# A change to a kernel

A Trainium2 kernel in Tile for eight cores. Each change is traced through the code before it is run; then its result is given, and at the end why.

## The inputs

From the reference program:

~~~python
kernel_name = 'mk_decoder_preln_d1_seqx_r8_586054'
~~~

The reference program's inputs, by name, type and shape, before any split over the cores:

~~~text
x: bfloat16 [1, 1024, 128]
ctx_1024: bfloat16 [1, 6404, 128]
L0_attn_W_dq: bfloat16 [128, 32]
L0_attn_W_uq: bfloat16 [32, 128]
L0_attn_W_dkv: bfloat16 [128, 32]
L0_attn_W_uk: bfloat16 [32, 128]
L0_attn_W_uv: bfloat16 [32, 128]
L0_attn_W_o: bfloat16 [128, 128]
L0_xattn_Wq: bfloat16 [128, 16, 8]
L0_xattn_Wk: bfloat16 [128, 16, 8]
L0_xattn_Wv: bfloat16 [128, 16, 8]
L0_xattn_Wo: bfloat16 [16, 8, 128]
L0_ffn_w_gate: bfloat16 [384, 128]
L0_ffn_w_up: bfloat16 [384, 128]
L0_ffn_w_down: bfloat16 [128, 384]
~~~

## The kernel

This version passes the check below. Parts that the changes do not touch are left out, as marked.

~~~python
import math
import ml_dtypes
import numpy as np
import concourse.bass as bass
from concourse import mybir
F32 = mybir.dt.float32
BF16 = mybir.dt.bfloat16
ALU = mybir.AluOpType
ACTF = mybir.ActivationFunctionType
AX = mybir.AxisListType
NEG = -1.0e30
MAGIC = 1.5 * 2.0**23
def input_shard_spec():
    return {}
def _const_tables():
    p = np.arange(128)
    ident = np.eye(128, dtype=np.float32)
    cent = np.eye(128, dtype=np.float32) - 1.0 / 128.0
    delta32 = np.zeros((128, 2, 4, 16), np.float32)
    e16 = np.zeros((128, 4, 16), np.float32)
    for r in range(128):
        delta32[r, (r % 32) // 16, :, r % 16] = 1.0
        if r % 32 < 16:
            e16[r, :, r % 32] = 1.0
    bd = np.zeros((128, 4), np.float32)
    bd[p, (p // 8) % 4] = 1.0
    ones_row = np.zeros((128, 128), np.float32)
    ones_row[::32, :] = 1.0
    vsel = np.zeros((128, 8), np.float32)
    for r in range(128):
        for g in range(8):
# ... lines 32 to 35 left out
    )
    core = np.zeros((8, 128, 384), np.float32)
    for c in range(8):
        i32 = (p % 32)[:, None]
# ... lines 40 to 45 left out
def kernel(tc, ins, outs):
    nc = tc.nc
    V, A, T, G = nc.vector, nc.scalar, nc.tensor, nc.gpsimd
# ... lines 49 to 57 left out
    PE_DVE = {mybir.EngineType.PE, mybir.EngineType.DVE}
    PAD = {mybir.EngineType.PE, mybir.EngineType.Activation, mybir.EngineType.DVE}
    groups = [list(range(8))]
    PC = 3 * 128 + 3 * 8 * 17
    def sync_after(inst, target):
        tc.add_manual_dep(
            inst.ins,
            target.ins.name,
            mybir.DependencyInfo(mybir.DependencyClass.Sync, mybir.DependencyReason.DATA),
            reason="pair the row tiles",
        )
    with contextlib.ExitStack() as es:
        cp = es.enter_context(tc.sbuf_pool(name="const", bufs=1))
        wp = es.enter_context(tc.sbuf_pool(name="work", bufs=1))
        pp = es.enter_context(tc.sbuf_pool(name="ptile", bufs=6))
        tp2 = es.enter_context(tc.sbuf_pool(name="ctile", bufs=1))
        sp = es.enter_context(tc.psum_pool(name="ps", bufs=3))
        mp = es.enter_context(tc.psum_pool(name="pm", bufs=1))
        A.preload_act_table_set("natural_log_exp_and_others")
        def ps2(dtype=F32, n=1024):
            return sp.tile([128, n], dtype, tag="S", name="S")
        def pm(dtype=F32, n=512):
            return mp.tile([128, n], dtype, tag="M", name="M")
        xr = x.rearrange("(j p) d -> p j d", p=128)
        xt = cp.tile([128, 8, 128], BF16, name="xt")
        nc.sync.dma_start(out=xt[:, 0:4, :], in_=xr[:, 0:4, :])
        xm = cp.tile([128, 128], BF16, name="xm")
        nc.sync.dma_start(
            out=xm[:].rearrange("p (a d) -> p a d", a=1),
            in_=x.rearrange("(i c) d -> i c d", c=8)[:, bass.ds(pid, 1), :],
        )
        tab = cp.tile([128, tab_np.shape[1]], BF16, name="tab")
        nc.scalar.dma_start(out=tab[:, 0:256], in_=tab_d[:, 0:256])
        wd = cp.tile([128, 64], BF16, name="wd")
        nc.scalar.dma_start(out=wd[:, 0:32], in_=ins["L0_attn_W_dq"][:, :])
        nc.scalar.dma_start(out=wd[:, 32:64], in_=ins["L0_attn_W_dkv"][:, :])
        wu = cp.tile([64, 3, 128], BF16, name="wu")
        for k, nm in enumerate(("L0_attn_W_uq", "L0_attn_W_uk", "L0_attn_W_uv")):
            G.dma_start(
                out=wu[:, k, :], in_=ins[nm][:, :].unsqueeze(0).broadcast_to([2, 32, 128])
            )
        ctx_o = cp.tile([128, 8, 128], BF16, name="ctx_o")
        nc.sync.dma_start(
            out=ctx_o[:, 0:6, :].rearrange("p (a c) d -> p a (c d)", a=1),
            in_=ctx[0:6144, :].rearrange("(r p c) d -> p r (c d)", r=8, p=128)[:, bass.ds(pid, 1), :],
        )
        wk = cp.tile([128, 128], BF16, name="wk")
        wv = cp.tile([128, 128], BF16, name="wv")
        nc.sync.dma_start(out=ctx_o[:, 6:8, :], in_=ctx[6144:6400, :].rearrange("(p c) d -> p c d", p=128))
        G.dma_start(out=wk[:], in_=ins["L0_xattn_Wk"].rearrange("d n h -> d (n h)"))
        G.dma_start(out=wv[:], in_=ins["L0_xattn_Wv"].rearrange("d n h -> d (n h)"))
        nc.sync.dma_start(out=xt[:, 4:8, :], in_=xr[:, 4:8, :])
        cm = cp.tile([128, 384], BF16, name="cm")
        nc.sync.dma_start(
            out=cm[:].rearrange("p (a k) -> p a k", a=1),
            in_=core_d[:].rearrange("c p k -> p c k")[:, bass.ds(pid, 1), :],
        )
        nc.sync.dma_start(out=tab[:, 256:], in_=tab_d[:, 256:])
        cf = cp.tile([128, f32_np.shape[1]], F32, name="cf")
        nc.sync.dma_start(out=cf[:], in_=f32_d[:])
        wq = cp.tile([128, 128], BF16, name="wq")
        wo_s = cp.tile([128, 128], BF16, name="wo_s")
        wo_x = cp.tile([128, 128], BF16, name="wo_x")
        ctx_l = cp.tile([4, 128], BF16, name="ctx_l")
        nc.sync.dma_start(out=ctx_l[:], in_=ctx[6400:6404, :])
        nc.sync.dma_start(out=wo_s[:], in_=ins["L0_attn_W_o"][:, :])
        nc.sync.dma_start(out=wq[:], in_=ins["L0_xattn_Wq"].rearrange("d n h -> d (n h)"))
        nc.sync.dma_start(out=wo_x[:], in_=ins["L0_xattn_Wo"].rearrange("n h d -> (n h) d"))
        wg = cp.tile([128, 3, 128], BF16, name="wg")
        nc.sync.dma_start(out=wg[:], in_=ins["L0_ffn_w_gate"].rearrange("(t p) d -> p t d", p=128))
        wup = cp.tile([128, 3, 128], BF16, name="wup")
        nc.sync.dma_start(out=wup[:], in_=ins["L0_ffn_w_up"].rearrange("(t p) d -> p t d", p=128))
        wdn = cp.tile([128, 384], BF16, name="wdn")
        nc.sync.dma_start(out=wdn[:], in_=ins["L0_ffn_w_down"][:, :])
        ident = tab[:, 0:128]
        cent = tab[:, 128:256]
        delta32 = tab[:, 256:384]
        e16 = tab[:, 384:448]
        ones_row = tab[:, 452:580]
        vsel = tab[:, 580:588]
        identf = cf[:, 0:128]
        neg32 = cm[:, 0:256]
        negt = cm[:, 256:384]
        oall = mp.tile([128, 512], F32, tag="O", name="oall")
        wuq4 = cp.tile([64, 4, 4, 4, 8], BF16, name="wuq4")
        L = cp.tile([128, 4, 128], BF16, name="L")
        aT_s = cp.tile([128, 128], BF16, name="aT_s")
        aT_x = cp.tile([128, 128], BF16, name="aT_x")
        wq4 = cp.tile([128, 4, 4, 4, 8], BF16, name="wq4")
        v_self = cp.tile([128, 8, 8, 32], BF16, name="v_self")
        kv_o = cp.tile([128, 2, PC], BF16, name="kv_o")
        kv_c = cp.tile([128, 2 * 128 + 2 * 8 * 17], BF16, name="kv_c")
        kv_all = [cp.tile([128, 8, PC], BF16, name=f"kv_all{k}") for k in range(2)]
        slots = [cp.tile([1, 8, k], F32, name=f"slot{n}") for n, k in enumerate((1, 2, 1, 1))]
        every = cp.tile([128, 8, 128], BF16, name="every")
        ones1 = cp.tile([1, 128], F32, name="ones1")
        inv1 = cp.tile([1, 128], F32, name="inv1")
        floors = cp.tile([1, 4], F32, name="floors")
        warm = cp.tile([128, 1], F32, name="warm")
        pars = [cp.tile([128, k], F32, name=f"par{n}") for n, k in enumerate((1, 2, 1, 1))]
        v_l = cp.tile([128, 8, 32], BF16, name="v_l")
        k_l = cp.tile([128, 32], BF16, name="k_l")
        cl = cp.tile([128, 4, 32], BF16, name="cl")
        qx = cp.tile([128, 2, 256], BF16, name="qx")
        qa = cp.tile([128, 512], BF16, name="qa")
        kmx = cp.tile([128, 6], BF16, name="kmx")
        kmb = cp.tile([128, 4], BF16, name="kmb")
        bnd = cp.tile([128, 2], F32, name="bnd")
        q_st = cp.tile([128, 256], BF16, name="q_st")
        m_st = cp.tile([128, 256], BF16, name="m_st")
        kv_st = cp.tile([128, 2, PC], BF16, name="kv_st")
        mxp = cp.tile([128, 4, 18], F32, name="mxp")
        mxx = cp.tile([128, 4], F32, name="mxx")
        unsafe = cp.tile([1, 1], mybir.dt.int32, name="unsafe")
        cc = es.enter_context(
            tc.collective(
                replica_groups=groups,
                shared_outs=[k[:] for k in kv_all] + [s[:] for s in slots] + [every[:]],
                sems=7,
            )
        )
        pad = es.enter_context(contextlib.ExitStack())
        pad.enter_context(tc.manual_schedule(engines=PAD))
        V.memset(wuq4[:], 0.0)
        V.memset(L[:], 0.0)
        V.memset(aT_s[:], 0.0)
        V.memset(aT_x[:], 0.0)
        V.memset(wq4[:], 0.0)
        V.memset(cl[:], 0.0)
        V.memset(v_l[:], 0.0)
        G.memset(kmb[:], 0.0)
        V.memset(oall[:], 0.0)
        kv_ov = kv_o[:, :, 384:].rearrange("p u (c g k) -> p u c g k", c=3, g=8)
        kv_cv = kv_c[:, 256:].rearrange("p (c g k) -> p c g k", c=2, g=8)
        G.memset(kv_o[:, :, 384:], 1.0)
        G.memset(kv_c[:, 256:], 1.0)
        G.memset(v_self[:], 0.0)
        G.memset(v_self[:, :, :, 16:17], 1.0)
        G.memset(ones1[:], 1.0)
        G.memset(inv1[:], 1.0 / 32767.0)
        G.memset(floors[:], 1e-12)
        G.memset(floors[:, 2:3], 65536.0e-12)
        G.memset(warm[:], 0.0)
        G.partition_all_reduce(warm[:], warm[:], 128, bass.bass_isa.ReduceOp.absmax)
        lnb = cp.tile([128, 2], F32, name="lnb")
        V.memset(lnb[:, 0:1], 1e-5)
        V.memset(lnb[:, 1:2], math.log(8.0**-0.5))
        def ln_stats(tiles, name, scaled=False):
            n = len(tiles)
            st = wp.tile([128, n, 6], F32, name=name + "_st")
            mv = wp.tile([128, n, 2], F32, name=name + "_mv")
            for k, t_ in enumerate(tiles):
                V.bn_stats(out=st[:, k, :], in_=t_)
            for k in range(n):
                V.bn_aggr(out=mv[:, k, :], in_=st[:, k, :])
            r = wp.tile([128, n], F32, name=name + "_r")
            l = wp.tile([128, n], F32, name=name + "_l")
            A.activation(out=l[:], in_=mv[:, :, 1], func=ACTF.Ln, bias=lnb[:, 0:1])
            m = n - 1 if scaled else n
            A.activation(out=r[:, 0:m], in_=l[:, 0:m], func=ACTF.Exp, scale=-0.5)
            if scaled:
                A.activation(out=r[:, m:n], in_=l[:, m:n], func=ACTF.Exp, scale=-0.5, bias=lnb[:, 1:2])
            return mv, r
        xT = wp.tile([128, 9, 128], BF16, name="xT")
        cs = wp.tile([128, 9, 32], F32, name="cs")
        cb = wp.tile([128, 9, 64], BF16, name="cb")
        cT = wp.tile([64, 9, 128], BF16, name="cT")
        kh = wp.tile([128, 1024], BF16, name="kh")
        kl = wp.tile([128, 1024], BF16, name="kl")
        qh = wp.tile([128, 512], BF16, name="qh")
        ql = wp.tile([128, 512], BF16, name="ql")
        wc = wp.tile([128, 2, 64], BF16, name="wc")
        SL = ((0, 5), (5, 9))
        SRC = (
            [xt[:, j, :] for j in range(4)] + [xm[:]],
            [xt[:, j, :] for j in range(4, 8)],
        )
        rst = {}
        def q_stats(half):
            rst[half] = ln_stats(SRC[half], f"ln1{half}", half == 0)[1]
        def q_xT(half):
            s0, s1 = SL[half]
            n = s1 - s0
            pt = ps2(BF16, 2048)
            for k in range(n):
                T.transpose(out=pt[:, 128 * k : 128 * k + 128], in_=SRC[half][k], identity=ident)
            A.copy(out=xT[:, s0:s1, :].rearrange("p j t -> p (j t)"), in_=pt[:, 0 : 128 * n])
        def q_c(half):
            s0, s1 = SL[half]
            pc = ps2()
            for k in range(s1 - s0):
                wsl = slice(0, 32) if s0 + k == 4 else slice(32, 64)
                o_ = pc[:, 32 * k : 32 * k + 32]
                T.matmul(out=o_, lhsT=xT[:, s0 + k, :], rhs=wc[:, 0, wsl], start=True, stop=False)
                T.matmul(out=o_, lhsT=xT[:, s0 + k, :], rhs=wc[:, 1, wsl], start=False, stop=True)
            return pc
        def q_cs(half, pc):
            s0, s1 = SL[half]
            n = s1 - s0
            V.tensor_tensor(
                out=cs[:, s0:s1, :],
                in0=pc[:, 0 : 32 * n].rearrange("p (j k) -> p j k", j=n),
                in1=rst[half][:].unsqueeze(2).broadcast_to([128, n, 32]),
                op=ALU.mult,
            )
            V.tensor_copy(out=cb[:, s0:s1, 0:32], in_=cs[:, s0:s1, :])
            V.tensor_tensor(
                out=cb[:, s0:s1, 32:64], in0=cs[:, s0:s1, :], in1=cb[:, s0:s1, 0:32], op=ALU.subtract
            )
        def q_cT(half):
            s0, s1 = SL[half]
            n = s1 - s0
            pt = ps2(BF16, 2048)
            for k in range(n):
                T.transpose(out=pt[0:64, 128 * k : 128 * k + 128], in_=cb[:, s0 + k, :], identity=ident)
            A.copy(out=cT[:, s0:s1, :].rearrange("p j t -> p (j t)"), in_=pt[0:64, 0 : 128 * n])
        def q_kq(half):
            t0 = 0 if half == 0 else 5
            pq = pm()
            for r in range(4):
                T.matmul(
                    out=pq[:, 0:256].rearrange("p (b r i) -> p r b i", b=4, r=4)[:, r, :, :],
                    lhsT=wuq4[:, r, :, :, :].rearrange("p a b c -> p (a b c)"),
                    rhs=cT[:, 4, 64 * half : 64 * half + 64].rearrange("p (b i) -> p b i", i=16),
                    start=True,
                    stop=True,
                )
            pk = ps2()
            T.matmul(
                out=pk[:, 0:512],
                lhsT=wu[:, 1, :],
                rhs=cT[:, t0 : t0 + 4, :].rearrange("p j t -> p (j t)"),
                start=True,
                stop=True,
            )
            return pq, pk
        def q_kq_copy(half, pq, pk):
            ks = slice(512 * half, 512 * half + 512)
            qs = slice(256 * half, 256 * half + 256)
            A.copy(out=kh[:, ks], in_=pk[:, 0:512])
            V.tensor_copy(out=qh[:, qs], in_=pq[:, 0:256])
            V.tensor_tensor(out=ql[:, qs], in0=pq[:, 0:256], in1=qh[:, qs], op=ALU.subtract)
            V.tensor_tensor(out=kl[:, ks], in0=pk[:, 0:512], in1=kh[:, ks], op=ALU.subtract)
        def q_v(half):
            t0 = 0 if half == 0 else 5
            pv = pm()
            for k in range(4):
                T.matmul(
                    out=pv[:, 128 * k : 128 * k + 128], lhsT=cT[:, t0 + k, :], rhs=wu[:, 2, :], start=True, stop=True
                )
            return pv
        def q_vcopy(half, pv, copy=A.copy):
            copy(
                out=v_self[:, 4 * half : 4 * half + 4, :, 0:16],
                in_=pv[:, 0:512].rearrange("p (j g k) -> p j g k", j=4, g=8),
            )
        mx = wp.tile([128, 2, 4, 4], F32, name="mx")
        mrow = wp.tile([128, 512], BF16, name="mrow")
        deferred = []
        def max_gen(a, u, hps=(0, 1)):
# ... lines 318 to 320 left out
            band = k0 + kn == nk
            pss = {hp: ps2() for hp in hps}
            hgs = [hg for hg in range(4) if hg // 2 in hps]
            qc = slice(128 * a, 128 * a + 128)
            def view(t):
                return t[:].rearrange("p (b k) -> p b k", b=2)[:, :, 0:kn]
            def reduce(hp, src=None):
                return V.tensor_reduce(
                    out=mx[:, u, a, 2 * hp : 2 * hp + 2], in_=view(src or pss[hp]), axis=AX.X, op=ALU.max
                )
            def evacuate(hp):
                t = wp.tile([128, 1024], F32, name=f"mxs{a}{u}{hp}")
                A.copy(out=view(t), in_=view(pss[hp]))
                deferred.append(lambda: reduce(hp, t))
            for step in range(4 if band else 3):
                for hg in hgs:
                    rows = slice(32 * hg, 32 * hg + 32)
                    c0 = 512 * (hg % 2)
                    ps = pss[hg // 2]
                    if step < 3:
                        T.matmul(
                            out=ps[:, c0 : c0 + kn],
                            lhsT=(qh, ql, qh)[step][rows, qc],
                            rhs=(kh, kh, kl)[step][rows, k0 : k0 + kn],
                            start=step == 0,
                            stop=step == 2 and not band,
                        )
                    else:
                        T.matmul(
                            out=ps[:, c0 + kn - 256 : c0 + kn],
                            lhsT=delta32[rows, :],
                            rhs=neg32[rows, :],
                            start=False,
                            stop=True,
                        )
                yield None
            yield reduce, evacuate
        def max_mm(a, u, hps=(0, 1)):
            for r in max_gen(a, u, hps):
                pass
            return r[0]
# ... lines 362 to 377 left out
        def sa_geom(half, jp):
            js = (2 * jp, 2 * jp + 1)
            c0 = [max(64 * j, 256 * half) for j in js]
            w = [256 * (half + 1) - c for c in c0]
            return js, c0, w, (0, w[0])
        def sa_s(half, jp, steps, pss=None, after=None):
            js, c0, w, off = sa_geom(half, jp)
            pss = pss or [ps2(), ps2()]
            for n, j in enumerate(js):
                diag = 64 * j >= 256 * half
                kc = slice(128 * j, 128 * j + 128)
                qc = slice(c0[n], c0[n] + w[n])
                for step in steps:
                    if step == 4 and not diag:
                        continue
                    for hg in range(4):
# ... lines 394 to 396 left out
                        if step < 4:
                            lhsT = (
                                kh[rows, kc] if step in (0, 2) else kl[rows, kc] if step == 1 else ones_row[rows, :]
                            )
                            rhs = (qh, qh, ql, mrow)[step][rows, qc]
                            mm = T.matmul(
# ... lines 403 to 406 left out
                                stop=step == 3 and not diag,
                                skip_group_check=True,
                            )
                        else:
                            mm = T.matmul(
                                out=ps[:, b0 : b0 + 64],
                                lhsT=negt[rows, :],
                                rhs=e16[rows, :],
                                start=False,
                                stop=True,
                                skip_group_check=True,
                            )
                        if after is not None:
# ... lines 420 to 422 left out
        def sa_e(half, jp, pss):
            _, _, w, _ = sa_geom(half, jp)
            pts, acts = [], []
            for hp in range(2):
                pt_ = pp.tile([128, 2, 512], BF16, tag="P", name="P")
# ... lines 428 to 433 left out
                )
                pts.append(pt_)
            return pts, acts
        UNITS = ((0,), (1,), (2,), (3,), (4,), (5,), (6, 7))
        def unit_geom(n):
            js = UNITS[n]
            c0 = [max(64 * j, 256) for j in js]
            w = [512 - c for c in c0]
            return js, c0, w, [sum(w[:k]) for k in range(len(js))]
        def unit_s(n):
            js, c0, w, off = unit_geom(n)
            ps = ps2()
            for hp in range(2):
                if hp == 1:
                    T.drain()
                for k, j in enumerate(js):
                    kc = slice(128 * j, 128 * j + 128)
                    qc = slice(c0[k], c0[k] + w[k])
                    diag = j >= 4
                    for step in range(5 if diag else 4):
                        for b in range(2):
                            hg = 2 * hp + b
                            rows = slice(32 * hg, 32 * hg + 32)
                            b0 = 512 * b + 256 * hp + off[k]
                            if step < 4:
                                T.matmul(
                                    out=ps[:, b0 : b0 + w[k]],
                                    lhsT=(kh[rows, kc], kl[rows, kc], kh[rows, kc], ones_row[rows, :])[step],
                                    rhs=(qh, qh, ql, mrow)[step][rows, qc],
                                    start=step == 0 and k == 0 and hp == 0,
                                    stop=step == 3 and not diag,
                                    skip_group_check=True,
                                )
                            else:
                                T.matmul(
                                    out=ps[:, b0 : b0 + 64],
                                    lhsT=negt[rows, :],
                                    rhs=e16[rows, :],
                                    start=False,
                                    stop=True,
                                    skip_group_check=True,
                                )
            return [ps]
        def unit_e(n, pss):
            _, _, w, _ = unit_geom(n)
            pt_ = pp.tile([128, 2, 512], BF16, tag="P", name="P")
            act = A.activation(
                out=pt_[:].rearrange("p b (h k) -> p b h k", h=2)[:, :, :, 0 : sum(w)],
                in_=pss[0][:].rearrange("p (b h k) -> p b h k", b=2, h=2)[:, :, :, 0 : sum(w)],
                func=ACTF.Exp,
            )
            return [pt_], [act]
        def unit_pv(n, pt_):
            js, c0, w, off = unit_geom(n)
            for k, j in enumerate(js):
                for g in range(8):
# ... lines 490 to 493 left out
                    T.matmul(
                        out=oall[32 * ct : 32 * ct + 32, o0 : o0 + w[k] // 2].rearrange("p (b k) -> p b k", k=32),
                        lhsT=v_self[:, j, g, :],
                        rhs=pt_[:, b, p0 : p0 + w[k]].rearrange("p (b k) -> p b k", k=64)[
                            :, :, 32 * e : 32 * e + 32
                        ],
                        start=False,
                        stop=False,
                        skip_group_check=True,
                    )
        def sa_pv(half, jp, pts, hp, start):
            js, c0, w, off = sa_geom(half, jp)
            for n, j in enumerate(js):
                for ct in range(4):
# ... lines 508 to 510 left out
                    T.matmul(
                        out=oall[32 * ct : 32 * ct + 32, o0 : o0 + w[n] // 2].rearrange("p (b k) -> p b k", k=32),
                        lhsT=v_self[:, j, g, :],
                        rhs=pts[hp][:, b, off[n] : off[n] + w[n]].rearrange("p (b k) -> p b k", k=64)[
                            :, :, 32 * e : 32 * e + 32
                        ],
                        start=(start and n == 0 and hp == 0),
                        stop=False,
                        skip_group_check=True,
                    )
        def attn_t(o_ap, aT, half, name, blocked, copy=None):
            copy = copy or V.tensor_copy
            osb = wp.tile([128, 256], F32, name=name + "_osb")
            if blocked:
                for h in range(2):
                    copy(
                        out=osb[:, 128 * h : 128 * h + 128].rearrange("p (r b i) -> p b r i", r=2, b=4),
                        in_=o_ap[:, 128 * h : 128 * h + 128].rearrange("p (b r i) -> p b r i", r=2, b=4),
                    )
            else:
                copy(out=osb[:], in_=o_ap)
            tp = pm()
            for k in range(4):
                T.transpose(out=tp[0:64, 128 * k : 128 * k + 128], in_=osb[:, 64 * k : 64 * k + 64], identity=identf)
            yield
            tv = tp[0:64, :].rearrange("q (h e c k) -> q h e c k", h=2, e=2, c=4)
            rden = wp.tile([64, 2, 2, 4], F32, name=name + "_rden")
            V.reciprocal(out=rden[:], in_=tv[:, :, :, :, 16])
            av = wp.tile([64, 2, 4, 2, 8], BF16, name=name + "_av")
            for e in range(2):
                V.tensor_tensor(
                    out=av[:, :, :, e, :],
                    in0=tv[:, :, e, :, 8 * e : 8 * e + 8],
                    in1=rden[:, :, e, :].unsqueeze(3).broadcast_to([64, 2, 4, 8]),
                    op=ALU.mult,
                )
            ta = pm(BF16, 1024)
            T.transpose(out=ta[:, 0:64], in_=av[:].rearrange("p a b c d -> p (a b c d)"), identity=ident[0:64, 0:64])
            yield
            copy(out=aT[:, bass.ds(half * 64, 64)], in_=ta[:, 0:64])
        def attn_out(aT, wo, resid, name, res):
            if name == "xa":
                with tc.If(flag[0] > 0):
                    cross_guarded()
            po = pm()
            T.matmul(out=po[:, 0:128], lhsT=aT[:], rhs=wo, start=True, stop=True)
            yield
            xo = wp.tile([128, 128], F32, name=name + "_x")
            V.tensor_tensor(out=xo[:], in0=po[:, 0:128], in1=resid, op=ALU.add)
            res.append(xo)
        def cross_q(x1, half):
            mv2, r2 = ln_stats([x1[:]], f"ln2{half}")
            yield
            xn2 = wp.tile([128, 128], BF16, name=f"xn2{half}")
# ... lines 565 to 570 left out
            xn2T = wp.tile([128, 64], BF16, name=f"xn2T{half}")
            (A.copy if half == 0 else V.tensor_copy)(out=xn2T[:], in_=ta[:, 64 * half : 64 * half + 64])
            pq = pm()
            for r in range(4):
# ... lines 575 to 582 left out
            if half == 0:
                A.activation(out=qx[:, half, :], in_=pq[:, 0:256], func=ACTF.Copy, scale=8.0**-0.5)
            else:
                V.tensor_scalar(
                    out=qx[:, half, :], in0=pq[:, 0:256], scalar1=8.0**-0.5, scalar2=None, op0=ALU.mult
                )
        x1s = []
        def sa_finish(half):
            yield from attn_t(oall[:, 0:256], aT_s, half, f"sa{half}", True, A.copy if half == 0 else None)
            yield from attn_out(aT_s, wo_s[:], xm[:], f"sa{half}", x1s)
            yield from cross_q(x1s[-1], half)
        ctx_t = tp2.tile([128, 1024], BF16, tag="ctxT", name="ctxT")
        def prep_t():
            t1 = pm(BF16, 1024)
            for k in range(8):
                T.transpose(out=t1[:, 128 * k : 128 * k + 128], in_=ctx_o[:, k, :], identity=ident)
            for k in range(2):
                A.copy(out=ctx_t[:, 512 * k : 512 * k + 512], in_=t1[:, 512 * k : 512 * k + 512])
        def prep_k(u, copy=A.copy):
            t2 = oall
            T.matmul(
                out=t2[:, 0:384], lhsT=wk[:], rhs=ctx_t[:, 384 * u : 384 * u + 384], start=True, stop=True
            )
            copy(out=kv_o[:, u, 0:384], in_=t2[:, 0:384])
        def prep_v(u, copy=A.copy):
            t3 = oall
            for k in range(3):
                c = 3 * u + k
# ... lines 611 to 621 left out
        def prep_send(u):
            inc = cc.remote_dma_broadcast_einops(
                kv_all[u][:], kv_o[:, u, :], remote_sem=cc.sems[u], repeat="R p f -> S p R f"
            )
            cc.wait_inc(cc.sems[u], inc, acquire=[kv_all[u][:]])
# ... lines 627 to 659 left out
        def k_of(c):
            if c < 2:
                return kv_c[:, 128 * c : 128 * c + 128]
            u, i = (c - 2) // 24, (c - 2) % 24
            return kv_all[u][:, i // 3, 128 * (i % 3) : 128 * (i % 3) + 128]
        def v_of(c, g):
            if c < 2:
                return kv_cv[:, c, g, :]
            u, i = (c - 2) // 24, (c - 2) % 24
            o = 384 + 136 * (i % 3) + 17 * g
            return kv_all[u][:, i // 3, o : o + 17]
        def cross_s(half, st, after):
            pss = [ps2(), ps2()]
            for n in range(2):
                kc = k_of(2 * st + n)
                for hg in range(4):
                    rows = slice(32 * hg, 32 * hg + 32)
                    b0 = 512 * (hg % 2) + 256 * n
                    mm = T.matmul(
                        out=pss[hg // 2][:, b0 : b0 + 256],
                        lhsT=kc[rows, :],
                        rhs=qx[rows, half, :],
                        start=True,
                        stop=True,
                    )
                    if after is not None:
                        sync_after(mm, after)
                        after = None
            return pss
        def cross_e(pss):
            pts, acts = [], []
            for hp in range(2):
                pt_ = pp.tile([128, 2, 512], BF16, tag="P", name="P")
                acts.append(
                    A.activation(out=pt_[:].rearrange("p a b -> p (a b)"), in_=pss[hp][:], func=ACTF.Exp)
                )
                pts.append(pt_)
            return pts, acts
        def cross_pv(base, st, pts, hp, start):
            for n in range(2):
                for ct in range(4):
                    g = 4 * hp + ct
                    b, e = ct // 2, ct % 2
                    T.matmul(
                        out=oall[32 * ct : 32 * ct + 17, base + 128 * hp : base + 128 * hp + 128],
                        lhsT=v_of(2 * st + n, g),
                        rhs=pts[hp][:, b, 256 * n + 128 * e : 256 * n + 128 * e + 128],
                        start=(start and hp == 0 and n == 0),
                        stop=False,
                        skip_group_check=True,
                    )
        def cross_last(half, base):
            ps = ps2()
            for hg in range(4):
                rows = slice(32 * hg, 32 * hg + 32)
                T.matmul(out=ps[rows, 0:256], lhsT=k_l[rows, :], rhs=qx[rows, half, :], start=True, stop=True)
            last_pv(ps, base)
        def last_pv(ps, base):
            pt_ = pp.tile([128, 2, 512], BF16, tag="P", name="P")
            A.activation(out=pt_[:, 0, 0:256], in_=ps[:, 0:256], func=ACTF.Exp)
            for g in range(8):
                ct, e = g % 4, g % 2
                T.matmul(
                    out=oall[32 * ct : 32 * ct + 32, base + 128 * (g // 4) : base + 128 * (g // 4) + 128],
                    lhsT=v_l[:, g, :],
                    rhs=pt_[:, 0, 128 * e : 128 * e + 128],
                    start=False,
                    stop=True,
                    skip_group_check=True,
                )
        LIMIT = 60.0
        flag = []
        def bound_k(n):
            if n < 4:
                src = kv_all[n // 2][:, 4 * (n % 2) : 4 * (n % 2) + 4, 0:384]
                V.tensor_reduce(out=kmx[:, n : n + 1], in_=src, axis=AX.XY, op=ALU.max, apply_absolute_value=True)
            else:
                for m, src in ((4, kv_c[:, 0:256]), (5, k_l[:])):
                    V.tensor_reduce(
                        out=kmx[:, m : m + 1], in_=src, axis=AX.X, op=ALU.max, apply_absolute_value=True
                    )
# ... lines 741 to 752 left out
            G.partition_all_reduce(bnd[:, 1:2], bnd[:, 0:1], 128, bass.bass_isa.ReduceOp.absmax)
            V.tensor_scalar(out=unsafe[:], in0=bnd[0:1, 1:2], scalar1=LIMIT, scalar2=None, op0=ALU.is_gt)
        def bound_load():
            flag.append(nc.values_load(unsafe[:], min_val=0, max_val=1))
        def cross_guarded():
            qf = qx[:].rearrange("p h q -> p (h q)")
            with tc.For_i(0, 4) as a:
                V.tensor_copy(out=q_st[:, 0:128], in_=qf[:, bass.ds(a * 128, 128)])
                def piece(k_rows, w, n):
                    for hp in range(2):
                        ps = ps2()
                        for e in range(2):
                            rows = slice(64 * hp + 32 * e, 64 * hp + 32 * e + 32)
                            T.matmul(
                                out=ps[:, 512 * e : 512 * e + w],
                                lhsT=q_st[rows, 0:128],
                                rhs=k_rows(rows),
                                start=True,
                                stop=True,
                            )
                        V.tensor_reduce(
                            out=mxp[:, 2 * hp : 2 * hp + 2, n],
                            in_=ps[:].rearrange("p (b k) -> p b k", b=2)[:, :, 0:w],
                            axis=AX.X,
                            op=ALU.max,
                        )
                piece(lambda rows: kv_c[rows, 0:256], 256, slice(0, 1))
                piece(lambda rows: k_l[rows, 0:4], 4, slice(1, 2))
                with tc.For_i(0, 8) as r:
                    for u in range(2):
                        V.tensor_copy(out=kv_st[:, u, :], in_=kv_all[u][:, bass.ds(r, 1), :])
                        piece(lambda rows: kv_st[rows, u, 0:384], 384, bass.ds(r + (2 + 8 * u), 1))
                V.tensor_reduce(out=mxx[:], in_=mxp[:], axis=AX.X, op=ALU.max)
                V.tensor_scalar(
                    out=L[:, 0, :].rearrange("p (h k) -> p h k", k=32)[:, :, 0],
                    in0=mxx[:],
                    scalar1=-1.0,
                    scalar2=None,
                    op0=ALU.mult,
                )
                pmr = pm()
                T.matmul(out=pmr[:, 0:128], lhsT=L[:, 0, :], rhs=ident, start=True, stop=True)
                V.tensor_copy(out=mrow[:, bass.ds(a * 128, 128)], in_=pmr[:, 0:128])
            with tc.For_i(0, 2) as half:
                V.tensor_copy(out=q_st[:], in_=qf[:, bass.ds(half * 256, 256)])
                V.tensor_copy(out=m_st[:], in_=mrow[:, bass.ds(half * 256, 256)])
                def chunk(k_rows, v_cols, start):
                    pss = [ps2(), ps2()]
                    for hg in range(4):
                        rows = slice(32 * hg, 32 * hg + 32)
                        o_ = pss[hg // 2][:, 512 * (hg % 2) : 512 * (hg % 2) + 256]
                        T.matmul(out=o_, lhsT=k_rows(rows), rhs=q_st[rows, :], start=True, stop=False)
                        T.matmul(out=o_, lhsT=ones_row[rows, :], rhs=m_st[rows, :], start=False, stop=True)
                    for hp in range(2):
                        pt_ = pp.tile([128, 2, 512], BF16, tag="P", name="P")
                        A.activation(
                            out=pt_[:, :, 0:256],
                            in_=pss[hp][:].rearrange("p (b k) -> p b k", b=2)[:, :, 0:256],
                            func=ACTF.Exp,
                        )
                        for ct in range(4):
                            T.matmul(
                                out=oall[32 * ct : 32 * ct + 17, 128 * hp : 128 * hp + 128],
                                lhsT=v_cols(4 * hp + ct),
                                rhs=pt_[:, ct // 2, 128 * (ct % 2) : 128 * (ct % 2) + 128],
                                start=start and hp == 0,
                                stop=False,
                                skip_group_check=True,
                            )
                for c in range(2):
                    chunk(lambda rows: k_of(c)[rows, :], lambda g: v_of(c, g), c == 0)
                with tc.For_i(0, 8) as r:
                    for u in range(2):
                        V.tensor_copy(out=kv_st[:, u, :], in_=kv_all[u][:, bass.ds(r, 1), :])
                        for k in range(3):
                            chunk(
                                lambda rows: kv_st[rows, u, 128 * k : 128 * k + 128],
                                lambda g: kv_st[:, u, 384 + 136 * k + 17 * g : 401 + 136 * k + 17 * g],
                                False,
                            )
                ps = ps2()
                for hg in range(4):
                    rows = slice(32 * hg, 32 * hg + 32)
                    T.matmul(out=ps[rows, 0:256], lhsT=k_l[rows, :], rhs=q_st[rows, :], start=True, stop=False)
                    T.matmul(
                        out=ps[rows, 0:256], lhsT=ones_row[rows, 0:32], rhs=m_st[rows, :], start=False, stop=True
                    )
                last_pv(ps, 0)
                for _ in attn_t(oall[:, 0:256], aT_x, half, "xg", False):
                    pass
        BASE = (256, 0)
        def pipeline(steps, bg, pss):
            def s_of(step, after):
                if step[0] == "x":
                    return cross_s(step[1], step[2], after)
                return unit_s(step[1])
            def e_of(step, pss):
                return cross_e(pss) if step[0] == "x" else unit_e(step[1], pss)
            def pv_of(step, pts, hp, first):
                if step[0] == "x":
                    cross_pv(BASE[step[1]], step[2], pts, hp, first)
                elif hp == 0:
                    unit_pv(step[1], pts[0])
            exps = []
            seen = set()
            prev = None
            for i, step in enumerate(steps):
                pts, acts = e_of(step, pss)
                exps += acts
                if i + 1 < len(steps):
                    pss = s_of(steps[i + 1], exps[-2])
                if prev is not None:
                    pv_of(prev[0], prev[1], 1, False)
                first = step[0] == "x" and step[1] not in seen
                if first:
                    seen.add(step[1])
                pv_of(step, pts, 0, first)
                prev = (step, pts)
                for fn in bg.get(i, ()):
                    fn()
            pv_of(prev[0], prev[1], 1, False)
        q_xT(0)
        pw = pm()
        T.matmul(out=pw[:, 0:64], lhsT=cent, rhs=wd[:], start=True, stop=True)
        q_stats(0)
        V.tensor_copy(out=wc[:, 0, :], in_=pw[:, 0:64])
        V.tensor_tensor(out=wc[:, 1, :], in0=pw[:, 0:64], in1=wc[:, 0, :], op=ALU.subtract)
        pc = q_c(0)
        q_cs(0, pc)
        q_cT(0)
        for r in range(4):
            V.tensor_copy(
                out=wuq4[:, r, :, r, :], in_=wu[:, 0, :].rearrange("p (g r d) -> p g r d", g=4, r=4)[:, :, r, :]
            )
        pq, pk = q_kq(0)
        q_stats(1)
        q_kq_copy(0, pq, pk)
        q_xT(1)
        red = max_mm(0, 0)
        pc = q_c(1)
        red(0)
        red(1)
        prep_t()
        red = max_mm(1, 0)
        prep_k(0)
        q_cs(1, pc)
        q_cT(1)
        red(0)
        red(1)
        pq, pk = q_kq(1)
        A.copy(out=kh[:, 512:1024], in_=pk[:, 0:512])
        V.tensor_copy(out=qh[:, 256:512], in_=pq[:, 0:256])
        V.tensor_tensor(out=ql[:, 256:512], in0=pq[:, 0:256], in1=qh[:, 256:512], op=ALU.subtract)
        prep_v(0)
        prep_send(0)
        max_row(0)
        V.tensor_tensor(out=kl[:, 512:1024], in0=pk[:, 0:512], in1=kh[:, 512:1024], op=ALU.subtract)
        for r in range(4):
            G.tensor_copy(
                out=wq4[:, r, :, r, :], in_=wq[:].rearrange("p (g r d) -> p g r d", g=4, r=4)[:, :, r, :]
            )
        ss0 = sa_s(0, 0, range(5))
        prep_k(1, V.tensor_copy)
        p0, _ = sa_e(0, 0, ss0)
        q_vcopy(0, q_v(0), V.tensor_copy)
        prep_v(1, V.tensor_copy)
        prep_send(1)
        ss1 = sa_s(0, 1, range(5))
        p1, _ = sa_e(0, 1, ss1)
        sa_pv(0, 0, p0, 0, True)
        sa_pv(0, 0, p0, 1, True)
        prep_c()
        m20 = max_gen(2, 0)
        next(m20)
        sa_pv(0, 1, p1, 0, False)
        sa_pv(0, 1, p1, 1, False)
        next(m20)
        fin = sa_finish(0)
        next(fin)
        next(m20)
        r20, e20 = next(m20)
        next(fin)
        next(fin)
        e20(0)
        m21 = max_gen(2, 1)
        for _ in range(4):
            next(m21)
        r21, e21 = next(m21)
        next(fin)
        r20(1)
        next(fin)
        next(fin)
        next(fin, None)
        r21(0)
        pss0 = cross_s(0, 0, None)
        r21(1)
        pad.close()
        last = prep_last()
        def dequant(w_ap, name):
            w4 = w_ap.rearrange("p (b k) -> p b k", k=32)
            s = wp.tile([128, 12], F32, name=name + "_s")
            V.tensor_reduce(out=s[:], in_=w4, axis=AX.X, op=ALU.max, apply_absolute_value=True)
            V.tensor_scalar(out=s[:], in0=s[:], scalar1=1.0 / 7.0, scalar2=1e-12, op0=ALU.mult, op1=ALU.max)
            si = wp.tile([128, 12], F32, name=name + "_si")
            V.reciprocal(out=si[:], in_=s[:])
            wn = wp.tile([128, 12, 32], F32, name=name + "_wn")
            V.tensor_tensor(out=wn[:], in0=w4, in1=si[:].unsqueeze(2).broadcast_to([128, 12, 32]), op=ALU.mult)
            V.tensor_scalar(out=wn[:], in0=wn[:], scalar1=MAGIC, scalar2=MAGIC, op0=ALU.add, op1=ALU.subtract)
            V.tensor_scalar(out=wn[:], in0=wn[:], scalar1=-8.0, scalar2=7.0, op0=ALU.max, op1=ALU.min)
            wb = wp.tile([128, 384], BF16, name=name + "_wb")
            V.tensor_tensor(
                out=wb[:].rearrange("p (b k) -> p b k", k=32),
                in0=wn[:],
                in1=s[:].unsqueeze(2).broadcast_to([128, 12, 32]),
                op=ALU.mult,
            )
            wT = cp.tile([128, 384], BF16, name=name + "_wT")
            tp = pm(BF16, 1024)
            for t in range(3):
                T.transpose(out=tp[:, 128 * t : 128 * t + 128], in_=wb[:, 128 * t : 128 * t + 128], identity=ident)
            V.tensor_copy(out=wT[:], in_=tp[:, 0:384])
            return wT
        def max_tail(u, hp):
            max_mm(3, u, (hp,))(hp)
        wts = {}
        def dq_bg(w_ap, name):
            wts[name] = dequant(w_ap, name)
        with tc.manual_schedule(engines=PE_DVE):
            steps = [("x", 0, k) for k in range(8)]
            xs = iter(range(8, 25))
            for n, gap in enumerate((2, 2, 2, 1, 1, 1, 0)):
                steps.append(("s", n))
                steps += [("x", 0, next(xs)) for _ in range(gap)]
            steps += [("x", 0, k) for k in xs]
            sa_end = steps.index(("s", 6))
            b0 = len(steps)
            steps += [("x", 1, k) for k in range(25)]
            fin1 = sa_finish(1)
            bg = {k: [] for k in range(len(steps))}
            bg[0] += [lambda: max_tail(0, 0)]
            bg[1] += [lambda: max_tail(0, 1)] + deferred
            bg[2] += [lambda: max_tail(1, 0)]
            bg[3] += [lambda: max_tail(1, 1)]
            bg[4] += [lambda: q_vcopy(1, q_v(1), V.tensor_copy)]
            bg[5] += [lambda: max_row(1)]
            bg[8] += [lambda: next(last, None)]
            bg[9] += [lambda: next(last, None)]
            bg[11] += [lambda: cross_last(0, 256)]
            bg[12] += [lambda: bound_k(0), lambda: bound_k(1)]
            bg[14] += [lambda: bound_k(2), lambda: bound_k(3), lambda: bound_k(4)]
            for k in range(sa_end + 1, b0):
                bg[k] += [lambda: next(fin1, None)]
            xa0 = attn_t(oall[:, 256:512], aT_x, 0, "xa0", False)
            for k in range(b0 + 1, b0 + 5):
                bg[k] += [lambda: next(xa0, None)]
            bg[b0 + 6] += [lambda: cross_last(1, 0)]
            bg[b0 + 7] += [bound_q]
            bg[b0 + 8] += [lambda: dq_bg(wg[:].rearrange("p t d -> p (t d)"), "wg")]
            bg[b0 + 10] += [lambda: dq_bg(wup[:].rearrange("p t d -> p (t d)"), "wu")]
            bg[b0 + 12] += [lambda: dq_bg(wdn[:], "wd")]
            bg[b0 + 14] += [bound_load]
            pipeline(steps, bg, pss0)
        x1 = x1s[-1]
        wgT, wuT, wdT = wts["wg"], wts["wu"], wts["wd"]
        for _ in attn_t(oall[:, 0:256], aT_x, 1, "xa1", False):
            pass
        x2s = []
        for _ in attn_out(aT_x, wo_x[:], x1[:], "xa", x2s):
            pass
        x2 = x2s[0]
        mv3, r3 = ln_stats([x2[:]], "ln3")
        xn3 = wp.tile([128, 128], F32, name="xn3")
        V.tensor_scalar(
            out=xn3[:], in0=x2[:], scalar1=mv3[:, 0, 0:1], scalar2=r3[:], op0=ALU.subtract, op1=ALU.mult
        )
        def global_scale(n, stats, k, lhsT=inv1):
            G.partition_all_reduce(pars[n][:], stats[:], 128, bass.bass_isa.ReduceOp.absmax)
            inc = cc.remote_dma_broadcast_einops(
                slots[n][:], pars[n][0:1, :], remote_sem=cc.sems[2 + n], repeat="R p f -> S p R f"
            )
            cc.wait_inc(cc.sems[2 + n], inc, acquire=[slots[n][:]])
            bp = pm()
            T.matmul(
# ... lines 1036 to 1048 left out
            sc = wp.tile([128, k], F32, name=f"sc{n}")
# ... lines 1050 to 1052 left out
            si = wp.tile([128, k], F32, name=f"si{n}")
            V.reciprocal(out=si[:], in_=sc[:])
            return sc, si
        def absmax(out_ap, in_ap):
            V.tensor_reduce(out=out_ap, in_=in_ap, axis=AX.X, op=ALU.max, apply_absolute_value=True)
        def quant(out_ap, in_ap, sc):
            V.tensor_scalar(out=out_ap, in0=in_ap, scalar1=sc, scalar2=MAGIC, op0=ALU.mult, op1=ALU.add)
            V.tensor_scalar(
                out=out_ap, in0=out_ap, scalar1=MAGIC + 32767.0, scalar2=MAGIC - 32768.0, op0=ALU.min, op1=ALU.max
            )
        def scaled(out_ap, in_ap, sc):
            V.tensor_scalar(out=out_ap, in0=in_ap, scalar1=MAGIC, scalar2=sc, op0=ALU.subtract, op1=ALU.mult)
        def ft(name, n=384, k=F32):
            return wp.tile([128, n], k, name=name)
        pad.enter_context(tc.manual_schedule(engines={mybir.EngineType.DVE}))
        st0, st1, st2, st3 = (ft(f"st{n}", k) for n, k in enumerate((1, 2, 1, 1)))
        absmax(st0[:], xn3[:])
        tA = ps2()
        T.transpose(out=tA[:, 0:128], in_=xn3[:], identity=identf)
        s0, i0 = global_scale(0, st0, 1)
# ... lines 1073 to 1075 left out
        scaled(xqT[:], tq[:, 0:128], s0[:, 0:1])
        pg = ps2()
        for u, w in enumerate((wgT, wuT)):
            for t in range(3):
# ... lines 1080 to 1111 left out
        l3 = wp.tile([1, 128], F32, name="l3")
# ... lines 1113 to 1121 left out
        V.tensor_scalar(out=oq[:], in0=tq[:], scalar1=MAGIC, scalar2=None, op0=ALU.subtract)
        pd = ps2()
        for t in range(3):
            T.matmul(
# ... lines 1126 to 1140 left out
~~~

## The check

Each version is built for the chip and then run in the instruction-level simulator with its race detector on. The run must end, and the outputs must be finite and agree with the reference within bounds. A version can fail by a data race, a semaphore race, a deadlock, NaN or inf, wrong values, a read of memory that it has not written, or a refusal by the build. The simulator fills memory that was never written with NaN and refuses most reads of bytes that still belong to an earlier tile. Tile gives a tile its slot at its first write; tiles of one tag take their slots in the order in which the code first writes them, while other ready work may be reordered; a deadlock over slots is found when the kernel is built.

## Change 1, to the kernel above

~~~diff
--- before.py
+++ after.py
@@ -153,6 +153,7 @@
         ones1 = cp.tile([1, 128], F32, name="ones1")
         inv1 = cp.tile([1, 128], F32, name="inv1")
         floors = cp.tile([1, 4], F32, name="floors")
+        zeros = cp.tile([128, 128], BF16, name="zeros")
         warm = cp.tile([128, 1], F32, name="warm")
         pars = [cp.tile([128, k], F32, name=f"par{n}") for n, k in enumerate((1, 2, 1, 1))]
         v_l = cp.tile([128, 8, 32], BF16, name="v_l")
@@ -198,6 +199,7 @@
         G.memset(floors[:], 1e-12)
         G.memset(floors[:, 2:3], 65536.0e-12)
         G.memset(warm[:], 0.0)
+        G.memset(zeros[:], 0.0)
         G.partition_all_reduce(warm[:], warm[:], 128, bass.bass_isa.ReduceOp.absmax)
         lnb = cp.tile([128, 2], F32, name="lnb")
         V.memset(lnb[:, 0:1], 1e-5)
@@ -840,6 +842,14 @@
                 last_pv(ps, 0)
                 for _ in attn_t(oall[:, 0:256], aT_x, half, "xg", False):
                     pass
+        def busy(o_, n):
+            for _ in range(n):
+                T.matmul(
+                    out=o_, lhsT=zeros[:], rhs=kh[:, 0:256], start=False, stop=False, skip_group_check=True
+                )
+        def fill(o_, n):
+            for _ in range(n):
+                T.matmul(out=o_[:, 0:256], lhsT=zeros[:], rhs=kh[:, 0:256], start=True, stop=True)
         BASE = (256, 0)
         def pipeline(steps, bg, pss):
             def s_of(step, after):
@@ -867,6 +877,7 @@
                 if first:
                     seen.add(step[1])
                 pv_of(step, pts, 0, first)
+                busy(oall[:, BASE[step[1]] : BASE[step[1]] + 256] if step[0] == "x" else oall[:, 0:256], 4)
                 prev = (step, pts)
                 for fn in bg.get(i, ()):
                     fn()
@@ -940,8 +951,12 @@
         r21, e21 = next(m21)
         next(fin)
         r20(1)
+        junk = ps2()
+        fill(junk, 4)
         next(fin)
+        fill(junk, 2)
         next(fin)
+        fill(junk, 3)
         next(fin, None)
         r21(0)
         pss0 = cross_s(0, 0, None)
~~~

### Trace

1. The diff by hunk.
 - Hunk 1 allocates `zeros`, [128,128] BF16, in pool `const`: 256 bytes per partition, own tag.
 - Hunk 2 adds `G.memset(zeros[:], 0.0)` on GpSimd, before the warm `partition_all_reduce`.
 - Hunk 3 defines `busy` (start=False into a given AP) and `fill` (start=True, columns 0:256).
 - Hunk 4 calls `busy` four times in each step of `pipeline`: `oall[:, 256:512]` for ("x",0,·), `oall[:, 0:256]` for ("x",1,·) and for ("s",·).
 - Hunk 5 takes `junk = ps2()` (tag "S", 3 slots of two banks) and puts 4, 2 and 3 matmuls into its first bank, between the `next(fin)` calls.
 - No hand-written semaphore changes.

2. Operands. `zeros` is SBUF BF16 and its memset is a legal GpSimd write. `kh[:, 0:256]` is BF16, 128 rows by 256 columns. The output is [128,256] fp32, 1024 bytes inside one 2 KiB bank. A stationary operand of 128 columns and a moving one of 256 are within limits. The conditional inside `busy(...)` evaluates `BASE[step[1]]` only for "x" steps, so the unit index 6 never reaches the two-entry tuple.

3. Who writes the bytes read? All of `zeros` is written by the memset. `kh[:, 0:512]` is written by `A.copy(out=kh[:, ks], in_=pk[:, 0:512])` in `q_kq_copy(0, ...)`, all 128 rows, since `lhsT=wu[:, 1, :]` has 128 columns. Both precede the first `fill` in code, and Tile orders the cross-engine reads. `kh` is finite, so 0 times `kh` is 0 and no NaN comes from this product.

4. Slots of tag "S" around `junk`. Tiles of m20: a0 (hp 0), a1 (hp 1). Tiles of m21: b0, b1.
 - Three `next(m20)` calls run its steps and the fourth gives r20/e20; a0 and a1 hold two slots.
 - `e20(0)` copies a0 out to SBUF, releasing its slot. m21's first step writes b0 (third slot) and b1 (a0's slot). Slots now: a1, b0, b1.
 - `r20(1)` reduces a1 and releases it. `junk` comes next in code and takes a1's slot at the first `fill`.
 - Slots now: junk, b0, b1, all full, until `r21(0)`.

 Could something between the fills need a fourth slot? The printed parts of `attn_t`, `attn_out` and `cross_q` use `pm()`, tag "M". Lines 565 to 570 of `cross_q`, where `ta` is made, are left out and are not guessed at.

5. Does the wait for a1 deadlock? The first `fill` waits on DVE's `r20(1)`, which needs m20's matmuls, earlier on TensorE. DVE work before `r20(1)` is the fourth `next(fin)`: the add of `po`, whose matmul was issued in the preceding `next(fin)`, and `ln_stats`. None of it needs a later TensorE instruction. No cycle.

6. After the fills, `r21(0)` frees b0 and `cross_s(0, 0, None)` allocates two tiles. Its two tiles take junk's slot, whose only users are TensorE matmuls, and b0's, free after `r21(0)`. `r21(1)` then reads b1, untouched. In the old order the first tile took a1's slot directly. The count holds at three.

7. Is the handover from `junk` to `cross_s` a TensorE bank conflict? The Trainium skill's PSUM page warns that different row tiles may not write one bank together. `fill` writes bank 0 only, with K=128, so it occupies every row group. In `cross_s`, `b0 = 512 * (hg % 2) + 256 * n` with hg=0 gives bank 0 on rows 0 to 31; hg=1 goes to bank 1, which `fill` never touched. The hg=0 matmul needs row group 0, which the full-height `fill` also uses, so they are not two disjoint row tiles running side by side. The tensor-engine page also states that matmuls start and complete in program order. No conflict appears.

8. `busy` in `oall`: does start=False overwrite or add correctly? The PSUM page says that a clear bit means overwrite and a set bit means add.
 - First step ("x",0,0): `cross_pv` with hp=0, n=0 has start=True for each ct, clears the bank's bits in that quadrant and sets columns 256:384. `busy` adds 0 there. Columns 384:512 have clear bits, so the first `busy` writes 0 and sets them.
 - Step 1: `pv_of(prev, ..., 1, False)` writes hp=1 at 384:512. It would have overwritten; now it adds to 0. Same value.
 - A middle x step adds 0 to set columns.

9. Rows 17 to 31 of each quadrant: `cross_pv` writes 17 rows, and the quadrant's bits may be set there over older data. `V.memset(oall[:], 0.0)` and later finite results fill those rows, so adding 0 is finite. `attn_t` uses columns 16 and below of each 32-row group, so their contents do not matter.

10. "s" steps: the bits of columns 0:256 were cleared by step 0's start. Unit 0 has w=256, hence `w[k] // 2` = 128 columns per write, and `unit_pv` runs eight g. Its index lines 490 to 493 are left out. Whichever columns it covers, `busy` either adds 0 after the product or places 0 where nothing has been accumulated, and later units add to that. Self-attention half 0's results in 0:256 were copied out in the first `next(fin)`, before the pipeline.

11. Does `busy` touch finished data? From `sa_end + 1`, `fin1` copies 0:256 while half 0 x steps busy 256:512. Half 1 begins at step b0: the order is prev hp=1 into 384:512, then hp=0 start=True at 0:128, then `busy` on 0:256, zeroing 128:256. fin1's copy of 0:256 came at `sa_end + 1`, before b0. Half 0's results at 256:512 are read by `xa0` from b0+1, and no later `busy` writes there. The last step busies 0:256, then hp=1 follows, then `attn_t` reads. All hold.

12. Engine conflicts on the `oall` bank: every `busy` shares the bank with DVE reads such as `copy(out=osb[:], in_=o_ap)`. Tile serialises same-bank accesses of two engines within one tensor. Neighbouring `oall` matmuls are K=128 (`v_of`, `v_self`, `v_l`), the same full row height, so no row-tile pairing arises. Can `prep_last` disturb this? Its lines are left out; the printed `cross_pv` already writes the same columns in that stretch.

13. Forecast. No fault follows from the printed lines. The riskiest new access is the first `fill` into `junk`, which fills the third "S" slot; `r20(1)`, placed just before `junk = ps2()`, closes it by releasing a1, and `r21(0)` frees the next slot for `cross_s`. The remaining doubt is the hidden part of `cross_q`. The version should pass.

Verdict before the run: it passes the check (chance of passing: 88 in 100).

### Result

The version passed the check.

## Why change 1 passed

A near version read memory that it had not written, or went out of bounds:

~~~text
concourse.bass_interp.WorkerFailure: Worker process crashed during simulation: 2 (exit code 1), 5 (exit code 1), 6 (exit code 1), 7 (exit code 1), 8 (exit code 1)
Worker 2 raised RuntimeError: Attempt to read data for sbuf tensor P_1450 (id: 135) accessed memory that's potentially conflicting with
- P_1310 (line 481, id: 129)
(The other workers' errors are in this exception's `raised`, and on stderr.)
~~~

From that version to this one:

~~~diff
--- before.py
+++ after.py
@@ -843,8 +843,8 @@
                 for _ in attn_t(oall[:, 0:256], aT_x, half, "xg", False):
                     pass
-        def busy(o_, rhs, n):
+        def busy(o_, n):
             for _ in range(n):
                 T.matmul(
-                    out=o_, lhsT=zeros[:], rhs=rhs[:, 0, 0:256], start=False, stop=False, skip_group_check=True
+                    out=o_, lhsT=zeros[:], rhs=kh[:, 0:256], start=False, stop=False, skip_group_check=True
                 )
         def fill(o_, n):
@@ -878,5 +878,5 @@
                     seen.add(step[1])
                 pv_of(step, pts, 0, first)
-                busy(oall[:, BASE[step[1]] : BASE[step[1]] + 256] if step[0] == "x" else oall[:, 0:256], pts[0], 4)
+                busy(oall[:, BASE[step[1]] : BASE[step[1]] + 256] if step[0] == "x" else oall[:, 0:256], 4)
                 prev = (step, pts)
                 for fn in bg.get(i, ()):
~~~

The place easiest to break is the moving operand of `busy`. It runs after every pipeline step and always reads 256 columns, so each of those bytes must belong to its tile and be written first. `rhs=kh[:, 0:256]` satisfies this: `A.copy(out=kh[:, ks], in_=pk[:, 0:512])` with half 0 wrote columns 0:512 on all 128 rows, and `kh` has a slot of its own in a `bufs=1` pool.

The near version read `pts[0][:, 0, 0:256]`. In an "s" step `unit_e` writes only `0 : sum(w)` of each 256-column block. Units 0 to 4 have w = 256, but unit 5 has 512 - 320 = 192, and unit 6 has 128 + 64 = 192. Columns 192:256 were then left to the slot's earlier owner.

The message gives the rule: reading `P_1450` touched bytes still held as `P_1310`. With `bufs=6` in rotation, unit 5's tile follows two x tiles, unit 4's, two x tiles and unit 3's, so the pair is likely unit 5 and unit 3.

The product with zero stays harmless: `start=False` adds 0 where a bit is set and writes 0 where `cross_pv`'s first start cleared it, as the PSUM page states.

The trace in hindsight. The forecast was right. Step 3 decided it: `kh` is fully written before any `busy` or `fill` reads it, which is exactly what the near version's operand lacked. Steps 8 to 11 support it on the accumulation side. Step 1 miscounts the calls: Hunk 4 calls `busy` once in each step, with n = 4, and that one call issues four matmuls. The recounts agree: three "S" slots with a1 released by `r20(1)`, w // 2 = 128 for unit 0, and `busy` on 0:256 only for half 1 and "s" steps. Steps 4, 10 and 12 left the hidden lines of `cross_q`, `unit_pv` and `prep_last` open. The pass settles those for the simulator and says nothing further about the chip.

To carry over. When dummy matmuls are added to a pipeline with mixed step kinds, check that their fixed-width moving operand was fully written in every kind of step, including the narrowest unit of a rotating tile.
